# A change to a kernel

A Trainium2 kernel in Tile for eight cores. Each change is traced through the code before it is run; then its result is given, and at the end why.

## The inputs

From the reference program:

~~~python
kernel_name = 'mk_macaron_d1_jaxref_r4_8f3172'
~~~

The reference program's inputs, by name, type and shape, before any split over the cores:

~~~text
L0_attn_x: bfloat16 [2, 1024, 512]
L0_attn_w_qkv: bfloat16 [1536, 512]
L0_attn_w_out: bfloat16 [512, 512]
L0_attn_b_out: bfloat16 [512]
L0_ffn_gate_up_proj: bfloat16 [8, 704, 512]
L0_ffn_down_proj: bfloat16 [8, 512, 352]
L0_ffn_router_w: bfloat16 [8, 512]
~~~

## The kernel

This version passes the check below.

~~~python
from concourse import mybir, bass
from concourse.masks import make_identity, make_upper_triangular
from concourse.libnrt import PhysicalAddress, get_dma_mask_from_physical, logical_to_physical_core_id
from concourse.kernels.custom_comms.operand import DstId, remote_transfer
G8 = [list(range(8))]
BF = mybir.dt.bfloat16
F32 = mybir.dt.float32
I32 = mybir.dt.int32
ACT = mybir.ActivationFunctionType
ALU = mybir.AluOpType
AX = mybir.AxisListType
E, H, D = 8, 352, 512
W = 118
HS = (0, 118, 234)
C = 64
LIMIT = C
SCALE = float(32 ** -0.5)
SAFE = 40.0
UNSAFE_ABOVE = (SAFE / SCALE) ** 2
SHARD = ("core_a", "core_b", "hbm")
def input_shard_spec():
    return {
        "L0_attn_x": ("core_a", ("core_b", "hbm"), None),
        "L0_ffn_gate_up_proj": (SHARD, None, None),
        "L0_ffn_down_proj": (SHARD, None, None),
    }
def engine_split(arm, ranks, per):
    odd = arm.node_id_4 & 1
    base = arm.logical - arm.logical % 8
    ps = logical_to_physical_core_id(arm.logical, odd, trn_type="TRN2")
    taken, res = 0, []
    for r in ranks:
        pd = logical_to_physical_core_id(base + r, odd, trn_type="TRN2")
        free = get_dma_mask_from_physical(ps, pd) & ~taken
        mine = [e for e in range(16) if free >> e & 1][:per]
        assert len(mine) == per, (ps, pd, len(mine))
        m = sum(1 << e for e in mine)
        taken |= m
        res.append((r, PhysicalAddress.from_phys(pd), m))
    return res
def group4_send(tc, cc, sem, src_of, dst_of):
    for arm in tc.SwitchCoreId([mybir.EngineType.Pool]):
        me = arm.logical % 8
        grp = [me // 4 * 4 + i for i in range(4)]
        cc.remote_dma_fused([
            remote_transfer(
                dst_ids=[DstId(rid=pa.rid, pnc=pa.pnc)], dma_engine_mask=m,
                remote_sem=sem.sem, src=src_of(r % 4), dst=dst_of(me % 4))
            for r, pa, m in engine_split(arm, grp, 4)])
def kernel(tc, ins, outs):
    nc = tc.nc
    x_in = ins["L0_attn_x"]
    wqkv, wout, bout = ins["L0_attn_w_qkv"], ins["L0_attn_w_out"], ins["L0_attn_b_out"]
    gup, dpj, rw = ins["L0_ffn_gate_up_proj"], ins["L0_ffn_down_proj"], ins["L0_ffn_router_w"]
    out = outs[0]
    pid = nc.sync.partition_id()
    hg = pid % 4
    with tc.sbuf_pool(name="const", bufs=1) as cp, tc.sbuf_pool(name="work", bufs=2) as wp:
        guT = [cp.tile([128, 8, 4 * 2 * W], BF, name=f"guT{p}") for p in range(3)]
        dpT = [cp.tile([128, 8, 3 * 256], BF, name=f"dpT{i}") for i in range(2)]
        hA = [cp.tile([128, 4, 4, 128], BF, name=f"hA{t}") for t in range(2)]
        oA = [cp.tile([128, 4, 128], BF, name=f"oA{t}") for t in range(2)]
        gath = [cp.tile([128, 8, n], BF, name=f"gath{i}") for i, n in enumerate((512, 256, 256))]
        shared = [t[:] for t in guT + dpT + hA + oA + gath]
        coll_cm = tc.collective(replica_groups=G8, shared_outs=shared, sems=13)
        cc = coll_cm.__enter__()
        S_W, S_H, S_O, S_F, S_P = cc.sems[0:5], cc.sems[5:7], cc.sems[7:9], cc.sems[9:12], cc.sems[12]
        ld_cm = tc.sbuf_pool(name="ld", bufs=1)
        ld = ld_cm.__enter__()
        x0 = cp.tile([128, 2, 512], BF, name="x0")
        gp = [ld.tile([W, 2, 512], BF, name=f"gp{p}") for p in range(3)]
        dp0 = ld.tile([128, 4, 352], BF, name="dp0")
        rw0 = cp.tile([8, 512], BF, name="rw0")
        wq0 = ld.tile([128, 3, 512], BF, name="wq0")
        wo0 = ld.tile([128, 4, 512], BF, name="wo0")
        bo0 = cp.tile([1, 512], BF, name="bo0")
        xv = x_in[0].rearrange("(t p) d -> p t d", p=128)
        gv = gup[0].rearrange("(s h) d -> h s d", s=2)
        nc.sync.dma_start(out=x0[:, 0, :], in_=xv[:, 0, :])
        nc.scalar.dma_start(out=x0[:, 1, :], in_=xv[:, 1, :])
        nc.sync.dma_start(out=gp[0][:], in_=gv[HS[0]:HS[0] + W])
        nc.scalar.dma_start(out=rw0[:], in_=rw[:, :])
        for p in (1, 2):
            nc.sync.dma_start(out=gp[p][:], in_=gv[HS[p]:HS[p] + W])
        nc.sync.dma_start(out=dp0[:], in_=dpj[0].rearrange("(c p) h -> p c h", p=128))
        def late_loads():
            nc.gpsimd.tensor_copy(wq0[0:1, 0, 0:1], gu_mine[1][0:1, 0, 0, 0:1])
            nc.gpsimd.tensor_copy(wo0[0:1, 0, 0:1], gu_mine[1][0:1, 0, 0, 0:1])
            wq_v = wqkv[:, :].rearrange("(s r) d -> r s d", s=3)
            nc.sync.dma_start(out=wq0[:], in_=wq_v[bass.ds(hg * 128, 128)])
            nc.sync.dma_start(out=wo0[:], in_=wout[:, :].rearrange("(c p) d -> p c d", p=128))
            nc.sync.dma_start(out=bo0[:], in_=bout[:].rearrange("(a d) -> a d", a=1))
        ident = cp.tile([128, 128], BF, name="ident")
        make_identity(nc, ident[:])
        triu = cp.tile([128, 128], BF, name="triu")
        make_upper_triangular(nc, triu[:], val=1.0, diag=True)
        iota = cp.tile([128, C], BF, name="iota")
        nc.gpsimd.iota(iota[:], pattern=[[1, C]], base=1, channel_multiplier=0, allow_small_or_imprecise_dtypes=True)
        ones_row = cp.tile([1, 128], BF, name="ones_row")
        nc.vector.memset(ones_row[:], 1.0)
        ones_sq = cp.tile([128, 128], BF, name="ones_sq")
        nc.vector.memset(ones_sq[:], 1.0)
        mhalf = cp.tile([128, 1], F32, name="mhalf")
        nc.vector.memset(mhalf[:], -0.5)
        heads = cp.tile([128, 4], BF, name="heads")
        nc.vector.memset(heads[:], 0.0)
        for h in range(4):
            nc.vector.memset(heads[h * 32:(h + 1) * 32, h:h + 1], 1.0)
        gu_mine = [ld.tile([128, 4, 2, W], BF, name=f"gu_mine{p}") for p in range(3)]
        dp_mine = [ld.tile([128, 3, 256], BF, name=f"dp_mine{i}") for i in range(2)]
        for i in range(2):
            nc.vector.memset(dp_mine[i][:], 0.0)
        wqT = cp.tile([128, 4, 384], BF, name="wqT")
        woT = cp.tile([128, 4, 512], BF, name="woT")
        rwT = cp.tile([128, 4, 8], BF, name="rwT")
        res = [cp.tile([128, 512], F32, name=f"res{t}") for t in range(2)]
        acc = [cp.tile([128, 512], F32, name=f"acc{t}") for t in range(2)]
        fin = [cp.tile([128, 512], BF, name=f"fin{t}") for t in range(2)]
        hT = cp.tile([128, 4, 256], BF, name="hT")
        hs = [cp.tile([128, 512], BF, name=f"h{t}") for t in range(2)]
        cw = [cp.tile([128, 8], F32, name=f"cw{t}") for t in range(2)]
        sel = [cp.tile([128, 8], BF, name=f"sel{t}") for t in range(2)]
        oh = [cp.tile([128, 8, C], BF, name=f"oh{t}") for t in range(2)]
        wo = [cp.tile([128, 8, C], BF, name=f"wo{t}") for t in range(2)]
        ohT = cp.tile([128, 8, 128], BF, name="ohT")
        keep = cp.tile([128, 1], F32, name="keep")
        def norm(src, h):
            st = wp.tile([128, 6], F32, name="bnst")
            nc.vector.bn_stats(out=st[:], in_=src)
            mv = wp.tile([128, 2], F32, name="mv")
            nc.vector.bn_aggr(out=mv[:], in_=st[:])
            ve = wp.tile([128, 1], F32, name="ve")
            nc.vector.tensor_scalar(ve[:], mv[:, 1:2], 1e-5, None, ALU.add)
            rs = wp.tile([128, 1], F32, name="rs")
            nc.gpsimd.tensor_tensor(rs[:], ve[:], mhalf[:], ALU.pow)
            nc.vector.tensor_scalar(h, src, mv[:, 0:1], rs[:], ALU.subtract, ALU.mult)
        def transpose4(dst, h, ps, tag):
            tp = ps.tile([128, 4, 128], BF, tag=tag, name="tph")
            for c in range(4):
                nc.tensor.transpose(tp[:, c, :], h[:, c * 128:(c + 1) * 128], ident[:])
            nc.vector.tensor_copy(dst, tp[:])
        def route(t, src, ps, tag):
            norm(src, hs[t][:])
            transpose4(hT[:, :, t * 128:(t + 1) * 128], hs[t], ps, tag)
            weights = choose(t, ps, tag)
            sp = ps.tile([128, 8], F32, tag=tag, name="sp")
            nc.tensor.matmul(sp[:], triu[:], sel[t][:], start=True, stop=True)
            sl = wp.tile([128, 8], BF, name="sl")
            nc.vector.tensor_tensor(sl[:], sp[:], sel[t][:], ALU.mult)
            nc.vector.tensor_tensor(oh[t][:], iota[:].unsqueeze(1).to_broadcast([128, 8, C]), sl[:].unsqueeze(2).to_broadcast([128, 8, C]), ALU.is_equal)
            weights()
            cwb = wp.tile([128, 8], BF, name="cwb")
            nc.vector.tensor_copy(cwb[:], cw[t][:])
            nc.gpsimd.tensor_tensor(wo[t][:], oh[t][:], cwb[:].unsqueeze(2).to_broadcast([128, 8, C]), ALU.mult)
        def choose(t, ps, tag):
            lp = ps.tile([128, 8], F32, tag=tag, name="lp")
            for c in range(4):
                nc.tensor.matmul(lp[:], hT[:, c, t * 128:(t + 1) * 128], rwT[:, c, :], start=c == 0, stop=c == 3)
            m8 = wp.tile([128, 8], F32, name="m8")
            nc.vector.max(m8[:], lp[:])
            nm = wp.tile([128, 1], F32, name="nm")
            nc.gpsimd.tensor_scalar(nm[:], m8[:, 0:1], -1.0, None, ALU.mult)
            mr = wp.tile([128, 8], F32, name="mr")
            nc.gpsimd.memset(mr[:], 3.0e38)
            nc.vector.tensor_copy(mr[:, 0:2], m8[:, 0:2])
            rp = wp.tile([128, 8], F32, name="rp")
            nc.vector.match_replace(rp[:], mr[:], lp[:], -3.0e38)
            nc.vector.tensor_tensor(sel[t][:], rp[:], lp[:], ALU.not_equal)
            ex = wp.tile([128, 8], F32, name="ex")
            nc.scalar.activation(ex[:], lp[:], ACT.Exp, bias=nm[:])
            def weights():
                sm = wp.tile([128, 1], F32, name="sm")
                nc.vector.scalar_tensor_tensor(ex[:], ex[:], 1.0, sel[t][:], ALU.mult, ALU.mult, accum_out=sm[:])
                rc = wp.tile([128, 1], F32, name="rc")
                nc.vector.reciprocal(rc[:], sm[:])
                nc.vector.tensor_scalar(cw[t][:], ex[:], rc[:], 0.25, ALU.mult, ALU.mult)
            return weights
        def experts(psf, wf, wfb, base, on_sums):
            hg = [wfb.tile([128, 2, 8, C], BF, name=f"hg{c}") for c in range(4)]
            aT = [wfb.tile([128, 3, 2, 128], BF, name=f"aT{i}") for i in range(4)]
            ysb = [[wfb.tile([128, 2, 256], BF, name=f"ysb{i}{j}") for j in range(4)] for i in range(2)]
            np_ = psf.tile([128, 2, 8], F32, tag="y", name="np")
            for t in range(2):
                nc.tensor.matmul(np_[:, t, :], ones_sq[:], sel[t][:], start=True, stop=True)
            for t in range(2):
                for c in range(4):
                    g = psf.tile([128, 8, C], F32, tag="gu", name="g", bufs=4)
                    nc.tensor.matmul(g[:].rearrange("p a b -> p (a b)"), hs[t][:, c * 128:(c + 1) * 128], oh[t][:].rearrange("p a b -> p (a b)"), start=True, stop=True)
                    if c % 2:
                        nc.vector.tensor_copy(hg[c][:, t], g[:])
                    else:
                        nc.scalar.copy(hg[c][:, t], g[:])
            mxc = wf.tile([128, 1], F32, name="mxc")
            nc.vector.tensor_reduce(mxc[:], np_[:].rearrange("p a b -> p (a b)"), AX.X, ALU.max)
            cnt = wf.tile([1, 1], I32, name="cnt")
            nc.vector.tensor_copy(cnt[:], mxc[0:1, :])
            nc.vector.tensor_scalar(keep[:], mxc[:], LIMIT + 0.5, None, ALU.is_le)
            n = nc.values_load(cnt[:], min_val=0, max_val=128)
            with tc.If(n > LIMIT):
                dense_loop(base, wf, psf)
            def down(i, ep):
                y = psf.tile([128, 2, 256], F32, tag="y", name="y")
                for e2 in range(2):
                    e = ep * 2 + e2
                    wd = dpT[i][:, e, :].rearrange("q (p d) -> q p d", p=3)
                    for p in range(3):
                        nc.tensor.matmul(y[:, e2, :], aT[ep][:W, p, e2, :], wd[:W, p, :], start=p == 0, stop=p == 2)
                nc.scalar.copy(ysb[i][ep][:], y[:])
            accp = [psf.tile([128, 2, 256], F32, name=f"accp{t}", bufs=1) for t in range(2)]
            def scatter(i):
                for e in range(E):
                    for t in range(2):
                        r = slice(64 * t, 64 * t + 64)
                        nc.tensor.matmul(accp[t][:, i, :], ohT[r, e, :], ysb[i][e // 2][r, e % 2, :], start=e == 0, stop=e == 7)
            for p in range(3):
                for ep in range(4):
                    hidden(p, ep, lambda c, e: hg[c][:, :, e, :], aT[ep], psf, wf)
                if p == 0:
                    tp = psf.tile([128, 8, 128], BF, tag="y", name="tpo")
                    for t in range(2):
                        for e in range(E):
                            nc.tensor.transpose(tp[64 * t:64 * t + 64, e, :], wo[t][:, e, :], ident[:])
                    nc.scalar.copy(ohT[:], tp[:])
            for i in range(2):
                for ep in range(4):
                    down(i, ep)
            for i in range(2):
                scatter(i)
            on_sums([a[:].rearrange("p a b -> p (a b)") for a in accp])
        def hidden(p, ep, moving, a, psf, wf):
            gu = psf.tile([128, 2, 2, 128], F32, tag="gu", name="gu", bufs=4)
            for e2 in range(2):
                e = ep * 2 + e2
                wg = guT[p][:, e, :].rearrange("q (c s w) -> q c s w", c=4, s=2)
                for s in range(2):
                    for c in range(4):
                        nc.tensor.matmul(gu[:W, s, e2, :], wg[:, c, s, :], moving(c, e), start=c == 0, stop=c == 3)
            th = wf.tile([128, 2, 128], F32, name="th")
            nc.scalar.activation(th[:W], gu[:W, 0], ACT.Tanh, scale=0.5)
            sg = wf.tile([128, 2, 128], F32, name="sg")
            nc.vector.scalar_tensor_tensor(sg[:W], th[:W], 1.0, gu[:W, 0], ALU.add, ALU.mult)
            nc.vector.tensor_tensor(a[:W, p], sg[:W], gu[:W, 1], ALU.mult)
        def dense(t, psf, wf, wfb, on_half):
            aT = [wfb.tile([128, 3, 2, 128], BF, name=f"aD{t}{i}") for i in range(4)]
            for ep in range(4):
                for p in range(3):
                    hidden(p, ep, lambda c, e: hT[:, c, t * 128:(t + 1) * 128], aT[ep], psf, wf)
            for i in range(2):
                cols = slice(i * 256, i * 256 + 256)
                for ep in range(4):
                    y = psf.tile([128, 2, 256], F32, tag="y", name="y")
                    for e2 in range(2):
                        e = ep * 2 + e2
                        wd = dpT[i][:, e, :].rearrange("q (p d) -> q p d", p=3)
                        for p in range(3):
                            nc.tensor.matmul(y[:, e2, :], aT[ep][:W, p, e2, :], wd[:W, p, :], start=p == 0, stop=p == 2)
                    for e2 in range(2):
                        e = ep * 2 + e2
                        dst = fin[t] if e == 7 else res[t]
                        nc.vector.scalar_tensor_tensor(dst[:, cols], y[:, e2, :], cw[t][:, e:e + 1], res[t][:, cols], ALU.mult, ALU.add)
                on_half(t, i)
        def dense_loop(base, wf, psf):
            with tc.For_i(0, E, 1) as e:
                a = wf.tile([128, 3, 256], BF, name="ad", bufs=1)
                for p in range(3):
                    wg = guT[p][:, bass.ds(e, 1), :].rearrange("q a (c s w) -> q (a c) s w", c=4, s=2)
                    gu = psf.tile([128, 2, 256], F32, tag="gu", name="gud", bufs=4)
                    for s in range(2):
                        for c in range(4):
                            nc.tensor.matmul(gu[:W, s, :], wg[:, c, s, :], hT[:, c, :], start=c == 0, stop=c == 3)
                    th = wf.tile([128, 256], F32, name="thd", bufs=1)
                    nc.scalar.activation(th[:W], gu[:W, 0, :], ACT.Tanh, scale=0.5)
                    sg = wf.tile([128, 256], F32, name="sgd", bufs=1)
                    nc.vector.scalar_tensor_tensor(sg[:W], th[:W], 1.0, gu[:W, 0, :], ALU.add, ALU.mult)
                    nc.vector.tensor_tensor(a[:W, p, :], sg[:W], gu[:W, 1, :], ALU.mult)
                for t in range(2):
                    y = psf.tile([128, 2, 256], F32, tag="y", name="yd")
                    for i in range(2):
                        wd = dpT[i][:, bass.ds(e, 1), :].rearrange("q a (p d) -> q (a p) d", p=3)
                        for p in range(3):
                            nc.tensor.matmul(y[:, i, :], a[:W, p, t * 128:(t + 1) * 128], wd[:W, p, :], start=p == 0, stop=p == 2)
                    nc.vector.scalar_tensor_tensor(base[t][:], y[:].rearrange("p a b -> p (a b)"), cw[t][:, bass.ds(e, 1)], base[t][:], ALU.mult, ALU.add)
        hL = [cp.tile([128, 4, 128], BF, name=f"hL{t}") for t in range(2)]
        passed = cc.remote_sem_update_broadcast(S_P).ins
        with (
            tc.psum_pool(name="psf1", bufs=2) as psf,
            tc.sbuf_pool(name="wf1", bufs=3) as wf,
            tc.sbuf_pool(name="wfb1", bufs=1) as wfb,
        ):
            incs = []
            def send(i, dst, src):
                incs.append(cc.remote_dma_broadcast_einops(dst[:], src, remote_sem=S_W[i], repeat="R p f -> S p R f"))
            def gu_piece(p):
                for half in range(2):
                    tp = psf.tile([128, 2, 2, W], BF, tag="gu", name="tpg", bufs=4)
                    for c in range(2):
                        for s in range(2):
                            nc.tensor.transpose(tp[:, c, s, :], gp[p][:, s, (2 * half + c) * 128:(2 * half + c + 1) * 128], ident[:W, :W])
                    nc.scalar.copy(gu_mine[p][:, 2 * half:2 * half + 2], tp[:])
                send(p, guT[p], gu_mine[p][:].rearrange("q c s w -> q (c s w)"))
            gu_piece(0)
            tp = psf.tile([128, 4, 8], BF, tag="y", name="tpr")
            for c in range(4):
                nc.tensor.transpose(tp[:, c, :], rw0[:, c * 128:(c + 1) * 128], ident[:8, :8])
            nc.scalar.copy(rwT[:], tp[:])
            route(0, x0[:, 0, :], psf, "y")
            gu_piece(1)
            route(1, x0[:, 1, :], psf, "y")
            late_loads()
            gu_piece(2)
            for p in range(3):
                tp = psf.tile([128, 4, 128], BF, tag="gu", name="tpd", bufs=4)
                for t in range(4):
                    nc.tensor.transpose(tp[:W, t, :], dp0[:, t, HS[p]:HS[p] + W], ident[:])
                for i in range(2):
                    nc.scalar.copy(dp_mine[i][:W, p, :], tp[:W, 2 * i:2 * i + 2, :])
            for i in range(2):
                nc.vector.memset(dp_mine[i][0:2, 2, :], 0.0)
                send(3 + i, dpT[i], dp_mine[i][:].rearrange("q p d -> q (p d)"))
            for i in range(5):
                cc.wait_inc(S_W[i], incs[i], acquire=[(guT + dpT)[i][:]])
            cc.wait_inc(S_P, passed.remote_sem_inc(), acquire=[t[:] for t in hA + oA])
            for t in range(2):
                nc.gpsimd.tensor_copy(res[t][:], x0[:, t, :])
            def first_sums(sums):
                with tc.manual_schedule(engines={mybir.EngineType.DVE}):
                    def add(t):
                        nc.vector.scalar_tensor_tensor(acc[t][:], sums[t], keep[:], res[t][:], ALU.mult, ALU.add)
                    def stats(t):
                        st = wf.tile([128, 6], F32, name="bnst1")
                        nc.vector.bn_stats(out=st[:], in_=acc[t][:])
                        mv = wf.tile([128, 2], F32, name="mv1")
                        nc.vector.bn_aggr(out=mv[:], in_=st[:])
                        ve = wf.tile([128, 1], F32, name="ve1")
                        nc.vector.tensor_scalar(ve[:], mv[:, 1:2], 1e-5, None, ALU.add)
                        rs = wf.tile([128, 1], F32, name="rs1")
                        nc.gpsimd.tensor_tensor(rs[:], ve[:], mhalf[:], ALU.pow)
                        return mv, rs
                    def scaled(t, mv, rs):
                        h = wf.tile([128, 512], BF, name="hln")
                        nc.vector.tensor_scalar(h[:], acc[t][:], mv[:, 0:1], rs[:], ALU.subtract, ALU.mult)
                        return h
                    def spread(t, h):
                        tp = psf.tile([128, 4, 128], BF, tag="y", name="tph")
                        for c in range(4):
                            nc.tensor.transpose(tp[:, c, :], h[:, c * 128:(c + 1) * 128], ident[:])
                        nc.scalar.copy(hL[t][:], tp[:])
                        src = hL[t][:].rearrange("p c t -> p (c t)")
                        group4_send(tc, cc, S_H[t], lambda r: src, lambda m: hA[t][:, m].rearrange("p c t -> p (c t)"))
                        cc.wait_inc(S_H[t], 16, acquire=[hA[t][:]])
                    add(0)
                    st0 = stats(0)
                    add(1)
                    h0 = scaled(0, *st0)
                    st1 = stats(1)
                    h1 = scaled(1, *st1)
                    spread(0, h0)
                    spread(1, h1)
            experts(psf, wf, wfb, res, first_sums)
            for c in range(4):
                tp = psf.tile([128, 7, 128], BF, tag="gu", name="tpw", bufs=4)
                for s in range(3):
                    nc.tensor.transpose(tp[:, s, :], wq0[:, s, c * 128:(c + 1) * 128], ident[:])
                for s in range(4):
                    nc.tensor.transpose(tp[:, 3 + s, :], wo0[:, s, c * 128:(c + 1) * 128], ident[:])
                nc.scalar.copy(wqT[:, c, :], tp[:, 0:3].rearrange("p a b -> p (a b)"))
                nc.scalar.copy(woT[:, c, :], tp[:, 3:7].rearrange("p a b -> p (a b)"))
        ld_cm.__exit__(None, None, None)
        qT = cp.tile([128, 2, 512], BF, name="qT")
        kT = cp.tile([128, 2, 512], BF, name="kT")
        va = cp.tile([128, 8, 4, 33], BF, name="va")
        nc.vector.memset(va[:, :, :, 32:33], 1.0)
        oT = [cp.tile([128, 4, 128], BF, name=f"oT{t}") for t in range(2)]
        def project(t, ps):
            pp = ps.tile([128, 512], F32, tag="o", name="pp")
            nc.tensor.matmul(pp[:], ones_row[:], bo0[:], start=True, stop=False)
            for g in range(4):
                nc.tensor.matmul(pp[:], oA[t][:, g, :], woT[:, g, :], start=False, stop=g == 3)
            nc.vector.tensor_tensor(res[t][:], pp[:], acc[t][:], ALU.add)
            norm(res[t][:], hs[t][:])
            transpose4(hT[:, :, t * 128:(t + 1) * 128], hs[t], ps, "o")
        with (
            tc.psum_pool(name="pso", bufs=2) as pso,
            tc.sbuf_pool(name="wa", bufs=2) as wa,
        ):
            pss_cm = tc.psum_pool(name="pss", bufs=3)
            pss = pss_cm.__enter__()
            banks = {}
            def qk_half(t, i, cs=range(4)):
                if 0 in cs:
                    banks[t, i] = pso.tile([128, 512], F32, tag="o", name="qk")
                ps = banks[t, i]
                for c in cs:
                    nc.tensor.matmul(ps[:], wqT[:, c, i * 128:(i + 1) * 128], hA[t][:, :, c, :], start=c == 0, stop=c == 3)
                if 3 in cs:
                    if i:
                        nc.scalar.copy(kT[:, t], ps[:])
                    else:
                        nc.vector.tensor_copy(qT[:, t], ps[:])
            def v_half(t, jj, ms=range(2)):
                if 0 in ms:
                    banks[t, 2 + jj] = pso.tile([128, 2, 128], F32, tag="o", name="vp")
                ps = banks[t, 2 + jj]
                for m in ms:
                    for c in range(4):
                        nc.tensor.matmul(ps[:, m, :], hA[t][:, 2 * jj + m, c, :], wqT[:, c, 256:384], start=c == 0, stop=c == 3)
                if 1 in ms:
                    nc.scalar.copy(va[:, t * 4 + 2 * jj:t * 4 + 2 * jj + 2, :, 0:32], ps[:].rearrange("p a (h d) -> p a h d", h=4))
            extra = {
                0: lambda: (qk_half(0, 1), qk_half(0, 0), v_half(0, 0), v_half(0, 1)),
                1: lambda: qk_half(1, 1, (0, 1)),
                2: lambda: qk_half(1, 1, (2, 3)),
                3: lambda: v_half(1, 0, (0,)),
                4: lambda: v_half(1, 0, (1,)),
                5: lambda: v_half(1, 1, (0,)),
                6: lambda: v_half(1, 1, (1,)),
                9: lambda: qk_half(1, 0, (0,)),
                10: lambda: qk_half(1, 0, (1,)),
                11: lambda: qk_half(1, 0, (2,)),
                12: lambda: qk_half(1, 0, (3,)),
                20: lambda: totals(0),
                23: lambda: joined(0, 0),
                24: lambda: joined(0, 1),
                25: lambda: joined(0, 2),
                26: lambda: (joined(0, 3), hand_over(0)),
                30: lambda: project(0, pso),
            }
            osb = [wa.tile([128, 8, 2, 4, 2, 33], BF, name=f"osb{q}", bufs=1) for q in range(2)]
            ow = [wa.tile([128, 8, 4, 128], BF, name=f"ow{q}", bufs=1) for q in range(2)]
            em = {}
            def maxes(qc, kh, hp, qt):
                if (qc, kh, hp) not in em:
                    em[qc, kh, hp] = (wa.tile([128, 4, 2, 4], F32, name="mx", bufs=4), wa.tile([128, 4, 2, 4], F32, name="em", bufs=4))
                mx, e = em[qc, kh, hp]
                sms = []
                for h2 in range(2):
                    r = (hp * 2 + h2) * 32
                    sm = pss.tile([128, 4, 128], F32, tag="sm", name="sm")
                    nc.tensor.matmul(sm[:].rearrange("p a b -> p (a b)"), qT[r:r + 32, qc, qt * 128:(qt + 1) * 128], kT[r:r + 32, kh, :], start=True, stop=True)
                    sms.append(sm)
                for h2 in range(2):
                    nc.vector.tensor_reduce(mx[:, qt, h2, :], sms[h2][:], AX.X, ALU.max)
            def exps(qc, kt, hp):
                s = []
                for h2 in range(2):
                    r = (hp * 2 + h2) * 32
                    s.append(pss.tile([128, 512], F32, tag="s", name="s"))
                    nc.tensor.matmul(s[h2][:], kT[r:r + 32, kt // 4, kt % 4 * 128:kt % 4 * 128 + 128], qT[r:r + 32, qc, :], start=True, stop=True)
                p = [wa.tile([128, 512], BF, name=f"p{h2}", bufs=5) for h2 in range(2)]
                return s, p
            def pv(qc, kt, hp, p):
                o = pso.tile([128, 4, 2, 33], F32, tag="o", name="o")
                for qt in range(4):
                    for h2 in range(2):
                        nc.tensor.matmul(o[:, qt, h2, :], p[h2][:, qt * 128:(qt + 1) * 128], va[:, kt, hp * 2 + h2, :], start=True, stop=True)
                nc.scalar.copy(osb[qc][:, kt, hp], o[:])
            def weigh(qc, kt, hp, eng):
                ob = osb[qc][:, kt, hp]
                w = wa.tile([128, 4, 2], F32, name="w", bufs=6)
                eng.tensor_tensor(w[:], ob[:, :, :, 32], em[qc, kt // 4, hp][1][:, :, :, kt % 4], ALU.mult)
                dst = ow[qc][:, kt].rearrange("p t (h d) -> p t h d", h=4)[:, :, hp * 2:hp * 2 + 2, :]
                eng.tensor_tensor(dst, ob[:, :, :, 0:32], w[:].unsqueeze(3).to_broadcast([128, 4, 2, 32]), ALU.mult)
            prs = [wa.tile([128, 4, 128], F32, name=f"prs{q}", bufs=1) for q in range(2)]
            def totals(qc):
                lt = wa.tile([128, 4, 4], F32, name="lt")
                for hp in range(2):
                    nc.vector.tensor_reduce(lt[:, :, 2 * hp:2 * hp + 2], osb[qc][:, :, hp, :, :, 32].rearrange("p k t h -> p t h k"), AX.X, ALU.add)
                rl = wa.tile([128, 4, 4], F32, name="rl")
                nc.vector.reciprocal(rl[:], lt[:])
                rx = wa.tile([128, 4, 4, 32], BF, name="rx")
                nc.gpsimd.tensor_copy(rx[:], rl[:].unsqueeze(3).to_broadcast([128, 4, 4, 32]))
                pr = pso.tile([128, 4, 128], F32, tag="o", name="prl")
                for qt in range(4):
                    nc.tensor.matmul(pr[:, qt, :], rx[:, qt].rearrange("p h d -> p (h d)"), ident[:], start=True, stop=True)
                nc.scalar.copy(prs[qc][:], pr[:])
            def joined(qc, qt):
                pj = pso.tile([128, 128], F32, tag="o", name="pj")
                for kt in range(8):
                    nc.tensor.matmul(pj[:], ow[qc][:, kt, qt, :], ident[:], start=kt == 0, stop=kt == 7)
                nc.vector.tensor_tensor(oT[qc][:, qt], pj[:], prs[qc][:, qt], ALU.mult)
            def hand_over(qc):
                group4_send(tc, cc, S_O[qc], lambda r: oT[qc][:, r, :], lambda m: oA[qc][:, m, :])
                cc.wait_inc(S_O[qc], 16, acquire=[oA[qc][:]])
            def exp_max(qc, kh, hp):
                mx, e = em[qc, kh, hp]
                nc.scalar.activation(e[:], mx[:], ACT.Exp, scale=-SCALE)
            lag = []
            def drain(n):
                while len(lag) > n:
                    qc, kt, hp, p = lag.pop(0)
                    pv(qc, kt, hp, p)
                    g, j = qc * 2 + kt // 4, kt % 4
                    if hp == 1:
                        if g > 0:
                            weigh((g - 1) // 2, (g - 1) % 2 * 4 + j, 1, nc.gpsimd)
                    else:
                        weigh(qc, kt, hp, nc.gpsimd)
                        if (qc, kt) == (1, 7):
                            for k in range(4, 8):
                                weigh(1, k, 1, nc.vector)
            with tc.manual_schedule(engines={mybir.EngineType.PE, mybir.EngineType.Activation}):
                step = 0
                for qc in range(2):
                    for kh in range(2):
                        for hp in (1, 0):
                            for j in range(4):
                                extra.pop(step, lambda: None)()
                                s, p = exps(qc, kh * 4 + j, hp)
                                maxes(qc, kh, 1 - hp, j)
                                for h2 in range(2):
                                    nc.scalar.activation(p[h2][:], s[h2][:], ACT.Exp, scale=SCALE)
                                lag.append((qc, kh * 4 + j, hp, p))
                                if step % 4 == 1 and step > 4:
                                    exp_max((step - 2) // 16, (step - 2) // 8 % 2, (step - 2) // 4 % 2)
                                drain(2)
                                step += 1
                exp_max(1, 1, 1)
                drain(0)
            pss_cm.__exit__(None, None, None)
            totals(1)
            for qt in range(4):
                joined(1, qt)
            hand_over(1)
            project(1, pso)
            ov = out[:, :, :].rearrange("b s d -> (b s) d").rearrange("(r t p) d -> p r t d", p=128, t=2)
            with (
                tc.psum_pool(name="psf2", bufs=2) as psf,
                tc.sbuf_pool(name="wf2", bufs=3) as wf,
                tc.sbuf_pool(name="wfb2", bufs=1) as wfb,
            ):
                def spread(k, t, cols, eng):
                    inc = cc.remote_dma_broadcast_einops(gath[k][:], fin[t][:, cols], remote_sem=S_F[k], repeat="R p f -> S p R f")
                    cc.wait_inc(S_F[k], inc, acquire=[gath[k][:]])
                    eng.dma_start(out=ov[:, :, t, cols], in_=gath[k][:])
                def on_half(t, i):
                    if t == 1:
                        spread(1 + i, 1, slice(i * 256, i * 256 + 256), nc.scalar if i else nc.sync)
                    elif i == 1:
                        spread(0, 0, slice(0, 512), nc.sync)
                for t in range(2):
                    choose(t, pso, "o")()
                    dense(t, psf, wf, wfb, on_half)
        coll_cm.__exit__(None, None, None)
~~~

## The check

Each version is built for the chip and then run in the instruction-level simulator with its race detector on. The run must end, and the outputs must be finite and agree with the reference within bounds. A version can fail by a data race, a semaphore race, a deadlock, NaN or inf, wrong values, a read of memory that it has not written, or a refusal by the build. The simulator fills memory that was never written with NaN and refuses most reads of bytes that still belong to an earlier tile. Tile gives a tile its slot at its first write; tiles of one tag take their slots in the order in which the code first writes them, while other ready work may be reordered; a deadlock over slots is found when the kernel is built.

## Change 1, to the kernel above

~~~diff
--- before.py
+++ after.py
@@ -15,8 +15,9 @@
 C = 64
 LIMIT = C
 SCALE = float(32 ** -0.5)
-SAFE = 40.0
+SAFE = 60.0
 UNSAFE_ABOVE = (SAFE / SCALE) ** 2
+UNSAFE_OP = ALU.is_gt
 SHARD = ("core_a", "core_b", "hbm")
 def input_shard_spec():
     return {
@@ -67,13 +68,13 @@
         S_W, S_H, S_O, S_F, S_P = cc.sems[0:5], cc.sems[5:7], cc.sems[7:9], cc.sems[9:12], cc.sems[12]
         ld_cm = tc.sbuf_pool(name="ld", bufs=1)
         ld = ld_cm.__enter__()
-        x0 = cp.tile([128, 2, 512], BF, name="x0")
+        x0 = ld.tile([128, 2, 512], BF, name="x0")
         gp = [ld.tile([W, 2, 512], BF, name=f"gp{p}") for p in range(3)]
         dp0 = ld.tile([128, 4, 352], BF, name="dp0")
-        rw0 = cp.tile([8, 512], BF, name="rw0")
+        rw0 = ld.tile([8, 512], BF, name="rw0")
         wq0 = ld.tile([128, 3, 512], BF, name="wq0")
         wo0 = ld.tile([128, 4, 512], BF, name="wo0")
-        bo0 = cp.tile([1, 512], BF, name="bo0")
+        bo0 = ld.tile([1, 512], BF, name="bo0")
         xv = x_in[0].rearrange("(t p) d -> p t d", p=128)
         gv = gup[0].rearrange("(s h) d -> h s d", s=2)
         nc.sync.dma_start(out=x0[:, 0, :], in_=xv[:, 0, :])
@@ -115,14 +116,15 @@
         rwT = cp.tile([128, 4, 8], BF, name="rwT")
         res = [cp.tile([128, 512], F32, name=f"res{t}") for t in range(2)]
         acc = [cp.tile([128, 512], F32, name=f"acc{t}") for t in range(2)]
+        b_bc = ld.tile([128, 512], F32, name="b_bc")
         fin = [cp.tile([128, 512], BF, name=f"fin{t}") for t in range(2)]
         hT = cp.tile([128, 4, 256], BF, name="hT")
         hs = [cp.tile([128, 512], BF, name=f"h{t}") for t in range(2)]
         cw = [cp.tile([128, 8], F32, name=f"cw{t}") for t in range(2)]
         sel = [cp.tile([128, 8], BF, name=f"sel{t}") for t in range(2)]
-        oh = [cp.tile([128, 8, C], BF, name=f"oh{t}") for t in range(2)]
-        wo = [cp.tile([128, 8, C], BF, name=f"wo{t}") for t in range(2)]
-        ohT = cp.tile([128, 8, 128], BF, name="ohT")
+        oh = [ld.tile([128, 8, C], BF, name=f"oh{t}") for t in range(2)]
+        wo = [ld.tile([128, 8, C], BF, name=f"wo{t}") for t in range(2)]
+        ohT = ld.tile([128, 8, 128], BF, name="ohT")
         keep = cp.tile([128, 1], F32, name="keep")
         def norm(src, h):
             st = wp.tile([128, 6], F32, name="bnst")
@@ -175,7 +177,7 @@
                 nc.vector.reciprocal(rc[:], sm[:])
                 nc.vector.tensor_scalar(cw[t][:], ex[:], rc[:], 0.25, ALU.mult, ALU.mult)
             return weights
-        def experts(psf, wf, wfb, base, on_sums):
+        def experts(psf, wf, wfb, base, gathered, on_sums):
             hg = [wfb.tile([128, 2, 8, C], BF, name=f"hg{c}") for c in range(4)]
             aT = [wfb.tile([128, 3, 2, 128], BF, name=f"aT{i}") for i in range(4)]
             ysb = [[wfb.tile([128, 2, 256], BF, name=f"ysb{i}{j}") for j in range(4)] for i in range(2)]
@@ -186,10 +188,11 @@
                 for c in range(4):
                     g = psf.tile([128, 8, C], F32, tag="gu", name="g", bufs=4)
                     nc.tensor.matmul(g[:].rearrange("p a b -> p (a b)"), hs[t][:, c * 128:(c + 1) * 128], oh[t][:].rearrange("p a b -> p (a b)"), start=True, stop=True)
-                    if c % 2:
+                    if t and c % 2:
                         nc.vector.tensor_copy(hg[c][:, t], g[:])
                     else:
                         nc.scalar.copy(hg[c][:, t], g[:])
+            gathered()
             mxc = wf.tile([128, 1], F32, name="mxc")
             nc.vector.tensor_reduce(mxc[:], np_[:].rearrange("p a b -> p (a b)"), AX.X, ALU.max)
             cnt = wf.tile([1, 1], I32, name="cnt")
@@ -308,18 +311,19 @@
             route(1, x0[:, 1, :], psf, "y")
             late_loads()
             gu_piece(2)
-            for p in range(3):
-                tp = psf.tile([128, 4, 128], BF, tag="gu", name="tpd", bufs=4)
-                for t in range(4):
-                    nc.tensor.transpose(tp[:W, t, :], dp0[:, t, HS[p]:HS[p] + W], ident[:])
+            def down_pieces():
+                for p in range(3):
+                    tp = psf.tile([128, 4, 128], BF, tag="gu", name="tpd", bufs=4)
+                    for t in range(4):
+                        nc.tensor.transpose(tp[:W, t, :], dp0[:, t, HS[p]:HS[p] + W], ident[:])
+                    for i in range(2):
+                        nc.scalar.copy(dp_mine[i][:W, p, :], tp[:W, 2 * i:2 * i + 2, :])
                 for i in range(2):
-                    nc.scalar.copy(dp_mine[i][:W, p, :], tp[:W, 2 * i:2 * i + 2, :])
-            for i in range(2):
-                nc.vector.memset(dp_mine[i][0:2, 2, :], 0.0)
-                send(3 + i, dpT[i], dp_mine[i][:].rearrange("q p d -> q (p d)"))
-            for i in range(5):
-                cc.wait_inc(S_W[i], incs[i], acquire=[(guT + dpT)[i][:]])
-            cc.wait_inc(S_P, passed.remote_sem_inc(), acquire=[t[:] for t in hA + oA])
+                    nc.vector.memset(dp_mine[i][0:2, 2, :], 0.0)
+                    send(3 + i, dpT[i], dp_mine[i][:].rearrange("q p d -> q (p d)"))
+                for i in range(5):
+                    cc.wait_inc(S_W[i], incs[i], acquire=[(guT + dpT)[i][:]])
+                cc.wait_inc(S_P, passed.remote_sem_inc(), acquire=[t[:] for t in hA + oA])
             for t in range(2):
                 nc.gpsimd.tensor_copy(res[t][:], x0[:, t, :])
             def first_sums(sums):
@@ -356,7 +360,12 @@
                     h1 = scaled(1, *st1)
                     spread(0, h0)
                     spread(1, h1)
-            experts(psf, wf, wfb, res, first_sums)
+            experts(psf, wf, wfb, res, down_pieces, first_sums)
+            bp = psf.tile([128, 512], F32, tag="y", name="bp")
+            nc.tensor.matmul(bp[:], ones_row[:], bo0[:], start=True, stop=True)
+            nc.scalar.copy(b_bc[:], bp[:])
+            for t in range(2):
+                nc.gpsimd.tensor_tensor(acc[t][:], acc[t][:], b_bc[:], ALU.add)
             for c in range(4):
                 tp = psf.tile([128, 7, 128], BF, tag="gu", name="tpw", bufs=4)
                 for s in range(3):
@@ -373,11 +382,11 @@
         oT = [cp.tile([128, 4, 128], BF, name=f"oT{t}") for t in range(2)]
         def project(t, ps):
             pp = ps.tile([128, 512], F32, tag="o", name="pp")
-            nc.tensor.matmul(pp[:], ones_row[:], bo0[:], start=True, stop=False)
             for g in range(4):
-                nc.tensor.matmul(pp[:], oA[t][:, g, :], woT[:, g, :], start=False, stop=g == 3)
+                nc.tensor.matmul(pp[:], oA[t][:, g, :], woT[:, g, :], start=g == 0, stop=g == 3)
             nc.vector.tensor_tensor(res[t][:], pp[:], acc[t][:], ALU.add)
             norm(res[t][:], hs[t][:])
+        def turned(t, ps):
             transpose4(hT[:, :, t * 128:(t + 1) * 128], hs[t], ps, "o")
         with (
             tc.psum_pool(name="pso", bufs=2) as pso,
@@ -386,6 +395,75 @@
             pss_cm = tc.psum_pool(name="pss", bufs=3)
             pss = pss_cm.__enter__()
             banks = {}
+            sq = wa.tile([128, 2, 2, 512], BF, name="sq", bufs=1)
+            oS = wa.tile([128, 2, 512], BF, name="oS", bufs=1)
+            nc.gpsimd.memset(oS[:], 0.0)
+            red = wa.tile([128, 2, 4], BF, name="red", bufs=1)
+            flag = wa.tile([4, 1], BF, name="flag", bufs=1)
+            unsafe = wa.tile([1, 1], I32, name="unsafe", bufs=1)
+            def norms():
+                ps = pso.tile([128, 2, 8, 4], F32, tag="o", name="nrm")
+                for i in range(2):
+                    for j in range(8):
+                        nc.tensor.matmul(ps[:, i, j, :], sq[:, i, j // 4, j % 4 * 128:j % 4 * 128 + 128], heads[:], start=True, stop=True)
+                nc.vector.tensor_reduce(red[:], ps[:].rearrange("p i j h -> p i h j"), AX.X, ALU.max)
+            def bounds():
+                ps = pso.tile([4, 2, 128], BF, tag="o", name="nrmT")
+                for i in range(2):
+                    nc.tensor.transpose(ps[:, i, :], red[:, i, :], ident[:])
+                top = wa.tile([4, 2], F32, name="top", bufs=1)
+                nc.vector.tensor_reduce(top[:], ps[:], AX.X, ALU.max)
+                prod = wa.tile([4, 1], F32, name="prod", bufs=1)
+                nc.vector.tensor_tensor(prod[:], top[:, 0:1], top[:, 1:2], ALU.mult)
+                nc.vector.tensor_scalar(flag[:], prod[:], UNSAFE_ABOVE, None, UNSAFE_OP)
+            def verdict():
+                ps = pso.tile([1, 1], F32, tag="o", name="vd")
+                nc.tensor.matmul(ps[:], ones_sq[0:4, 0:1], flag[:], start=True, stop=True)
+                nc.vector.tensor_copy(unsafe[:], ps[:])
+            def exact():
+                n = nc.values_load(unsafe[:], min_val=0, max_val=4)
+                qf = qT[:].rearrange("p t q -> p (t q)")
+                with tc.If(n > 0):
+                    with tc.For_i(0, 8, 1) as qt:
+                        osl = wa.tile([128, 128], BF, name="osl", bufs=1)
+                        qx = wa.tile([128, 128], BF, name="sqx", bufs=1)
+                        nc.vector.tensor_copy(qx[:], qf[:, bass.ds(qt * 128, 128)])
+                        for h in range(4):
+                            r = slice(h * 32, h * 32 + 32)
+                            ss = [pss.tile([128, 4, 128], F32, tag="s", name="ss") for _ in range(2)]
+                            mx = wa.tile([128, 8], F32, name="smx", bufs=1)
+                            for kh in range(2):
+                                nc.tensor.matmul(ss[kh][:].rearrange("p a b -> p (a b)"), qx[r, :], kT[r, kh, :], start=True, stop=True)
+                                nc.vector.tensor_reduce(mx[:, 4 * kh:4 * kh + 4], ss[kh][:], AX.X, ALU.max)
+                            nb = wa.tile([128, 8], F32, name="snb", bufs=1)
+                            nc.vector.tensor_scalar(nb[:], mx[:], -SCALE, None, ALU.mult)
+                            pe = wa.tile([128, 8, 128], BF, name="spe", bufs=1)
+                            lj = wa.tile([128, 8], F32, name="slj", bufs=1)
+                            for k in range(8):
+                                nc.scalar.activation(pe[:, k, :], ss[k // 4][:, k % 4, :], ACT.Exp, bias=nb[:, k:k + 1], scale=SCALE, accum_out=lj[:, k:k + 1])
+                            low = wa.tile([128, 1], F32, name="slow", bufs=1)
+                            nc.vector.tensor_reduce(low[:], nb[:], AX.X, ALU.min)
+                            rel = wa.tile([128, 8], F32, name="srel", bufs=1)
+                            nc.vector.tensor_scalar(rel[:], nb[:], low[:], -1.0, ALU.subtract, ALU.mult)
+                            nc.scalar.activation(rel[:], rel[:], ACT.Exp)
+                            tot = wa.tile([128, 1], F32, name="stot", bufs=1)
+                            nc.vector.scalar_tensor_tensor(rel[:], rel[:], 1.0, lj[:], ALU.mult, ALU.mult, accum_out=tot[:])
+                            nc.vector.reciprocal(tot[:], tot[:])
+                            nc.vector.tensor_scalar(rel[:], rel[:], tot[:], None, ALU.mult)
+                            for k in range(8):
+                                nc.vector.tensor_scalar(pe[:, k, :], pe[:, k, :], rel[:, k:k + 1], None, ALU.mult)
+                            tp = pss.tile([128, 8, 128], BF, tag="sm", name="stp")
+                            for k in range(8):
+                                nc.tensor.transpose(tp[:, k, :], pe[:, k, :], ident[:])
+                            pT = wa.tile([128, 8, 128], BF, name="spT", bufs=1)
+                            nc.vector.tensor_copy(pT[:], tp[:])
+                            ov_ = pss.tile([128, 32], F32, tag="sm", name="sov")
+                            for k in range(8):
+                                nc.tensor.matmul(ov_[:], pT[:, k, :], va[:, k, h, 0:32], start=k == 0, stop=k == 7)
+                            nc.vector.tensor_copy(osl[:, h * 32:h * 32 + 32], ov_[:])
+                        tp = pss.tile([128, 128], BF, tag="sm", name="sot")
+                        nc.tensor.transpose(tp[:], osl[:], ident[:])
+                        nc.vector.tensor_copy(oS[:].rearrange("p t q -> p (t q)")[:, bass.ds(qt * 128, 128)], tp[:])
             def qk_half(t, i, cs=range(4)):
                 if 0 in cs:
                     banks[t, i] = pso.tile([128, 512], F32, tag="o", name="qk")
@@ -397,6 +475,8 @@
                         nc.scalar.copy(kT[:, t], ps[:])
                     else:
                         nc.vector.tensor_copy(qT[:, t], ps[:])
+                    src = (kT if i else qT)[:, t]
+                    nc.gpsimd.tensor_tensor(sq[:, i, t], src, src, ALU.mult)
             def v_half(t, jj, ms=range(2)):
                 if 0 in ms:
                     banks[t, 2 + jj] = pso.tile([128, 2, 128], F32, tag="o", name="vp")
@@ -418,12 +498,17 @@
                 10: lambda: qk_half(1, 0, (1,)),
                 11: lambda: qk_half(1, 0, (2,)),
                 12: lambda: qk_half(1, 0, (3,)),
+                14: norms,
+                15: bounds,
+                16: verdict,
+                19: exact,
                 20: lambda: totals(0),
-                23: lambda: joined(0, 0),
-                24: lambda: joined(0, 1),
-                25: lambda: joined(0, 2),
-                26: lambda: (joined(0, 3), hand_over(0)),
-                30: lambda: project(0, pso),
+                21: lambda: joined(0, 0),
+                22: lambda: joined(0, 1),
+                23: lambda: joined(0, 2),
+                24: lambda: (joined(0, 3), hand_over(0)),
+                28: lambda: project(0, pso),
+                31: lambda: turned(0, pso),
             }
             osb = [wa.tile([128, 8, 2, 4, 2, 33], BF, name=f"osb{q}", bufs=1) for q in range(2)]
             ow = [wa.tile([128, 8, 4, 128], BF, name=f"ow{q}", bufs=1) for q in range(2)]
@@ -468,7 +553,7 @@
                 rl = wa.tile([128, 4, 4], F32, name="rl")
                 nc.vector.reciprocal(rl[:], lt[:])
                 rx = wa.tile([128, 4, 4, 32], BF, name="rx")
-                nc.gpsimd.tensor_copy(rx[:], rl[:].unsqueeze(3).to_broadcast([128, 4, 4, 32]))
+                nc.vector.tensor_copy(rx[:], rl[:].unsqueeze(3).to_broadcast([128, 4, 4, 32]))
                 pr = pso.tile([128, 4, 128], F32, tag="o", name="prl")
                 for qt in range(4):
                     nc.tensor.matmul(pr[:, qt, :], rx[:, qt].rearrange("p h d -> p (h d)"), ident[:], start=True, stop=True)
@@ -479,6 +564,9 @@
                     nc.tensor.matmul(pj[:], ow[qc][:, kt, qt, :], ident[:], start=kt == 0, stop=kt == 7)
                 nc.vector.tensor_tensor(oT[qc][:, qt], pj[:], prs[qc][:, qt], ALU.mult)
             def hand_over(qc):
+                n = nc.values_load(unsafe[:], engines=[mybir.EngineType.Pool], min_val=0, max_val=4)
+                with tc.If(n > 0):
+                    nc.gpsimd.tensor_copy(oT[qc][:].rearrange("p a b -> p (a b)"), oS[:, qc])
                 group4_send(tc, cc, S_O[qc], lambda r: oT[qc][:, r, :], lambda m: oA[qc][:, m, :])
                 cc.wait_inc(S_O[qc], 16, acquire=[oA[qc][:]])
             def exp_max(qc, kh, hp):
@@ -489,11 +577,7 @@
                 while len(lag) > n:
                     qc, kt, hp, p = lag.pop(0)
                     pv(qc, kt, hp, p)
-                    g, j = qc * 2 + kt // 4, kt % 4
-                    if hp == 1:
-                        if g > 0:
-                            weigh((g - 1) // 2, (g - 1) % 2 * 4 + j, 1, nc.gpsimd)
-                    else:
+                    if hp == 0:
                         weigh(qc, kt, hp, nc.gpsimd)
                         if (qc, kt) == (1, 7):
                             for k in range(4, 8):
@@ -511,7 +595,11 @@
                                     nc.scalar.activation(p[h2][:], s[h2][:], ACT.Exp, scale=SCALE)
                                 lag.append((qc, kh * 4 + j, hp, p))
                                 if step % 4 == 1 and step > 4:
-                                    exp_max((step - 2) // 16, (step - 2) // 8 % 2, (step - 2) // 4 % 2)
+                                    g, hq = (step - 2) // 8, (step - 2) // 4 % 2
+                                    exp_max(g // 2, g % 2, hq)
+                                    if hq:
+                                        for k in range(4):
+                                            weigh(g // 2, g % 2 * 4 + k, 1, nc.gpsimd)
                                 drain(2)
                                 step += 1
                 exp_max(1, 1, 1)
@@ -522,6 +610,7 @@
                 joined(1, qt)
             hand_over(1)
             project(1, pso)
+            turned(1, pso)
             ov = out[:, :, :].rearrange("b s d -> (b s) d").rearrange("(r t p) d -> p r t d", p=128, t=2)
             with (
                 tc.psum_pool(name="psf2", bufs=2) as psf,
~~~

### Trace

1. Hunks in order.
- Constants: `SAFE` 60, new `UNSAFE_OP`.
- `x0`, `rw0`, `bo0`, `oh`, `wo`, `ohT` move from `cp` to `ld`; `b_bc` is new in `ld`.
- `experts` takes `gathered`; the t=0 gather copies all go to ScalarE.
- `dp0` transposes, two sends, and the `S_W`/`S_P` waits move into `down_pieces`.
- The bias becomes `bp` (tag "y"), `b_bc` and a GpSimd add into `acc`; `project` loses its bias matmul and `turned` is split off.
- New `sq`, `oS`, `red`, `flag`, `unsafe`, `norms`, `bounds`, `verdict`, `exact`, with tags "o", "s", "sm".
- `extra` indices move; `rx` goes to VectorE; `hand_over` gains an `If`; `weigh` for hp=1 moves to the `exp_max` step.

2. Do the moved tiles outlive `ld`? `ld_cm.__exit__` follows the first PSUM block. `x0` is last read by the `res` copy, `oh` by the gathers, `wo` by the `tpo` transposes, `ohT` by `scatter`, `bo0` by `bp`, and `b_bc` by the `acc` adds. All come before the exit, and `project` no longer names `bo0`.

3. Do the moved waits still precede their readers? `gathered()` runs after the eight `g` tiles and before `tc.If(n > LIMIT)`. `dense_loop`, `hidden` and `down` are the readers of `guT` and `dpT`, and all come later. `dp_mine` is zeroed, filled for three p, then sent. `S_P` is waited before `first_sums` reaches `group4_send`. In tag "gu" the three `tpd` tiles follow eight `g` tiles with four slots, and each is evacuated by a copy, so no holder waits on a later tile.

4. Bias arithmetic. `scaled` and `stats` read `acc` before `nc.gpsimd.tensor_tensor(acc[t][:], acc[t][:], b_bc[:], ALU.add)`, so the first norm sees no bias, as before. `project` then starts its group with `start=g == 0` and adds `acc`, which holds the bias once. GpSimd touches only SBUF because ScalarE carries `bp` out of PSUM.

5. Space is close, so bytes per partition in the final phase are added, each tile padded to 32.
- Shared tiles: 45312 + 24576 + 8192 + 2048 + 16384 = 96512.
- Small constants 1216; `wqT`, `woT`, `rwT` 7232; `res` through `keep` without the moved tiles 14496; `hL` 2048; `qT`, `kT`, `va`, `oT` 8256. `cp` is 129760.
- `wp`: 13 tags × 2 × 32 = 832.
- `wa`, old: `osb` 16896, `ow` 16384, `prs` 4096, `mx`/`em` 1024, `p` 10240, `w` 192, `lt`/`rl` 256, `rx` 2048 = 51136.
- `wa`, new: `sq` 4096, `oS` 2048, five small tiles 160, `exact` tiles 4800 = 11104.
- `wf2` 6144 and `wfb2` 12288.
The sum is 211264. The Trainium skill's SBUF page leaves about 208 KiB, 212992 bytes, after the descriptor scratch. The old sum is 210400, so growth is 864 and about 1,600 remain. The first phase is 130592 + `ld` 37152 + `wf1` 13376 + `wfb1` 22528 = 203648. Both fit, the former narrowly.

6. PSUM banks. The attention block has "o" ×2, "s" ×3, "sm" ×3, eight in all. `nrm` is 256 bytes, `stp` 2048, each within one bank. `exact` holds two "s" tiles at once and one "sm". `norms` uses `start=True, stop=True` on separate columns; clearing bits does not alter data, so sharing a bank is harmless.

7. The moved `weigh` calls, by hand. Step 5: (5-2)//4%2 = 0, so `exp_max(0,0,0)`. Step 9: g = 0, hq = 1; maxes for hp=1 ran at steps 4 to 7, and the pv of steps 0 to 3 drained by step 5. So `weigh(0, 0..3, 1)` has both inputs. Step 17: g = 1, k 4 to 7, pv of steps 8 to 11 drained by step 13. Step 25: group (1,0). Group (1,1) follows `exp_max(1,1,1)`, in `drain(0)` when (1,7) with hp=0 is popped. Every (kt, 1) slice is written once.

8. Are `ow[0]` and `osb[0]` complete at the earlier `joined(0, 0)`? Step 15's entry drains at step 17, with its hp=0 weigh, and hp=1 was queued at step 17 as well. `totals(0)` at 20 and `joined` at 21 come after in code, with `prs[0]` between. All hold.

9. Check operands. `sq[:, i, t]` is [128, 512] bf16; the last part, i=0 t=1, is written at step 12 and read at step 14. `norms` multiplies by `heads`, four 32-row indicators, giving [128, 4]. `red` is bf16 of a max, not a sum. `bounds` transposes [128, 4] to [4, 128] in a bf16 PSUM tile. `verdict` contracts K=4 into [1,1], copied to int32. The reduce reads one PSUM input; `prod` has two SBUF inputs from partition 0. Could a builder check refuse the bf16 `red`? Only a max is taken, so nothing accumulates there.

10. Is `exact` sound if taken? `kT`, `va`, and `qT` for both halves exist by step 12. `nb` = -SCALE·max, `low` its minimum, `rel` = exp(m_k - max) ≤ 1, then weights over `tot`. `osl` is [q, hd]; `sot` makes [hd, q], the layout of `oT`. If not taken, `oS` holds the memset zeros and is not copied. The threshold (60/SCALE)² is 115200 on squared norms, bounding exponents by 60, near 1e26, finite in fp32 and bf16.

11. Could the PE or ScalarE order, fixed by `manual_schedule`, stall? `norms` waits on GpSimd `sq`, whose inputs were issued at step 12; `bounds` and `verdict` wait on VectorE, which holds nothing from later PE steps. `exact` loads `unsafe` on all engines after step 16. `project(0)` at 28 needs every peer's send from step 24, which needs only earlier steps. `turned(0)` at 31 follows `norm`. No cycle appears. How the builder places an `If` inside a manual schedule is not printed.

12. `hand_over`: `n` is loaded on Pool alone and the body is one GpSimd copy [128, 512] to [128, 512], before the send that reads `oT`. Tile's tracked dependencies order it after `joined`'s VectorE write. The semaphore count of 16 is unchanged.

13. Weighing: no certain fault was found. The riskiest new access is `exact` reading `unsafe` inside the manual schedule; it is closed by `nc.vector.tensor_copy(unsafe[:], ps[:])` at step 16, three steps earlier. Residual risks are the margin of about 1,600 bytes and builder rules on control flow. The forecast is that the version passes.

Verdict before the run: it passes the check (chance of passing: 77 in 100).

### Result

The version passed the check.

## Why change 1 passed

A near version read memory that it had not written, or went out of bounds:

~~~text
concourse.bass_interp.WorkerFailure: Worker process crashed during simulation: 1 (exit code 1), 2 (exit code 1), 3 (exit code 1), 4 (exit code 1), 5 (exit code 1), 6 (exit code 1), 7 (exit code 1), 8 (exit code 1)
Worker 1 raised RuntimeError: Attempt to read data for sbuf tensor ow0_2026 (id: 161) accessed memory that's potentially conflicting with
- b_bc_174 (line 119, id: 46)
(The other workers' errors are in this exception's `raised`, and on stderr.)
~~~

From that version to this one:

~~~diff
--- before.py
+++ after.py
@@ -578,9 +578,5 @@
                     qc, kt, hp, p = lag.pop(0)
                     pv(qc, kt, hp, p)
-                    g, j = qc * 2 + kt // 4, kt % 4
-                    if hp == 1:
-                        if g > 0:
-                            weigh((g - 1) // 2, (g - 1) % 2 * 4 + j, 1, nc.gpsimd)
-                    else:
+                    if hp == 0:
                         weigh(qc, kt, hp, nc.gpsimd)
                         if (qc, kt) == (1, 7):
@@ -600,5 +596,9 @@
                                 lag.append((qc, kh * 4 + j, hp, p))
                                 if step % 4 == 1 and step > 4:
-                                    exp_max((step - 2) // 16, (step - 2) // 8 % 2, (step - 2) // 4 % 2)
+                                    g, hq = (step - 2) // 8, (step - 2) // 4 % 2
+                                    exp_max(g // 2, g % 2, hq)
+                                    if hq:
+                                        for k in range(4):
+                                            weigh(g // 2, g % 2 * 4 + k, 1, nc.gpsimd)
                                 drain(2)
                                 step += 1
~~~

The fragile place is `21: lambda: joined(0, 0)`: it multiplies `ow[0][:, kt, 0, :]` for all eight `kt`, so `kt` 0 to 7 of both `hp` must be written earlier in the code. The rule comes from the check: most reads may not meet bytes that still hold another tile's data.

`extra` runs at the head of a step and `drain(2)` near its end, so an entry from step s is popped at step s+2. In the near version, `weigh((g - 1) // 2, (g - 1) % 2 * 4 + j, 1, nc.gpsimd)` ran on pops of the next group's hp=1 entries. Those of steps 16 to 19 pop at 18 to 21, so `weigh(0, 7, 1)` was traced after `joined(0, 0)`. Columns 64 to 127 of `ow[0][:, 7]` were then unwritten. The message names `ow0` against `b_bc`, an `ld` tile released earlier. Only `joined` reads `ow[0]`, and `joined(0, 0)` is the only one of its calls traced before a write that it needs, so it is the reader.

This version writes `weigh(0, 4..7, 1)` at step 17, under `if hq:`, right after `exp_max(0, 1, 1)`. The hp=0 slice of `kt` 7 comes at step 17 too. In the kernel before change 1, `joined(0, 0)` stood at step 23, after the step-21 pop.

On a chip. No chip run of this version is shown, and a pass in the simulator leaves that open.

The trace in hindsight. No step's conclusion is false. Step 3's list of the readers of `guT` and `dpT` is incomplete: `dense` also reads `dpT`, but it comes later too, so the order it claims holds. Steps 7 and 8 decided the case: "hp=1 was queued at step 17 as well" recounts correctly, since (17-2)//8 = 1 and (17-2)//4 % 2 = 1, and steps 8 to 11 drain by step 13. Step 13 nevertheless named the `unsafe` load as riskiest rather than this order.

Step 5's sums recompute to 211264 and 203648 bytes, and the build accepted them. Step 11 left the placement of an `If` inside the manual schedule to unprinted builder code; the pass settles that it builds and runs in the simulator. Whether the unsafe branch of step 10 was taken is not shown by the result.

To carry over. When a consumer moves to an earlier step of a software-pipelined loop, compute the step at which its last producer is emitted, including the drain lag and whether the extra work precedes the drain within the step.
